# Low-part computation of the expert-weight split moved from VectorE to GpSimd in the mixer phase

A Trainium2 kernel in raw Bass, reviewed for correctness before it was run.

## The reference

~~~python
import numpy as np
import jax
import jax.numpy as jnp
def _softmax(x, axis=-1):
    return jax.nn.softmax(x, axis=axis)
def _gelu(x):
    return jax.nn.gelu(x, approximate=True)
def _silu(x):
    return jax.nn.silu(x)
def _sigmoid(x):
    return jax.nn.sigmoid(x)
def _layernorm(x, axis=-1, eps=1e-05):
    m = jnp.mean(x, axis=axis, keepdims=True)
    v = jnp.var(x, axis=axis, keepdims=True)
    return (x - m) / jnp.sqrt(v + eps)
def _scatter_add(tgt, idx, src, axis=0):
    return tgt.at[idx].add(src)
def _segment_sum(src, seg, n):
    return jax.ops.segment_sum(src, seg, n)
kernel_name = 'mk_xattn_ffn_d1_seqx_r4_145707'
def setup_inputs(seed: int=0):
    np.random.seed(seed)
    _w = jnp.asarray
    def _rec_inputs():
        import jax
        import jax.numpy as jnp
        _rk = jax.random.key(seed)
        x = -7.109e-05 + 0.9999 * jax.random.normal(jax.random.fold_in(_rk, 1), (4, 512, 512), jnp.float32)
        _lenS = 512 - jax.random.randint(jax.random.fold_in(_rk, 7), (4,), 0, max(1, 512 // 4) + 1, jnp.int32)
        _lenS2 = 512 - jax.random.randint(jax.random.fold_in(_rk, 8), (4,), 0, max(1, 512 // 4) + 1, jnp.int32)
        _ctx_2048P = jax.random.normal(jax.random.fold_in(_rk, 11), (4, 16, 512), jnp.float32)
        _ctx_2048c = jax.random.dirichlet(jax.random.fold_in(_rk, 511), 0.3 * jnp.ones((16,), jnp.float32), (4, 512))
        _ctx_2048t = jnp.einsum('bsk,bkd->bsd', _ctx_2048c, _ctx_2048P)
        _ctx_2048t = _ctx_2048t * jax.lax.rsqrt(jnp.mean(jnp.square(_ctx_2048t)) + 1e-12) * 0.953939
        ctx_2048 = -3.05549e-07 + 0.0199987 * (_ctx_2048t + 0.3 * jax.random.normal(jax.random.fold_in(_rk, 611), (4, 512, 512), jnp.float32))
        return (x, ctx_2048)
    x, ctx_2048 = _rec_inputs()
    def _L0_xattn_setup():
        import jax, jax.numpy as jnp
        import numpy as np
        FP8_MAX = 448.0
        ACT_EPS = 0.0001
        W_EPS = 1e-06
        BLK = 128
        def quant_dequant_act_1x128(x):
            E, M, K = x.shape
            xb = x.reshape(E, M, K // BLK, BLK)
            amax = jnp.max(jnp.abs(xb), axis=-1, keepdims=True)
            safe = jnp.maximum(amax, ACT_EPS)
            q = (xb * (FP8_MAX / safe)).astype(jnp.float8_e4m3fn)
            return (q.astype(jnp.float32) * (safe / FP8_MAX)).reshape(E, M, K)
        def quant_dequant_weight_128x128(w):
            E, N, K = w.shape
            wb = w.reshape(E, N // BLK, BLK, K // BLK, BLK)
            amax = jnp.max(jnp.abs(wb), axis=(2, 4), keepdims=True)
            safe = jnp.maximum(amax, W_EPS)
            q = (wb * (FP8_MAX / safe)).astype(jnp.float8_e4m3fn)
            return (q.astype(jnp.float32) * (safe / FP8_MAX)).reshape(E, N, K)
        key = jax.random.key(seed)
        kx, kw = jax.random.split(key)
        E, M, K, N = (8, 1024, 512, 512)
        x = jax.random.normal(kx, (E, M, K), dtype=jnp.float32)
        weight = jax.random.normal(kw, (E, N, K), dtype=jnp.float32) * 0.02
        return {'x': x, 'weight': weight}
    _L0_xattn_all = _L0_xattn_setup()
    _L0_xattn_in = {k: v for k, v in _L0_xattn_all.items() if k in ()}
    del _L0_xattn_all
    def _L0_ffn_setup():
        import jax, jax.numpy as jnp
        import numpy as np
        ROPE_THETA = 1000000.0
        TOP_K = 2
        def rmsnorm(x, w, eps=1e-06):
            xf = x.astype(jnp.float32)
            n = jax.lax.rsqrt(jnp.mean(xf * xf, axis=-1, keepdims=True) + eps)
            return (xf * n).astype(x.dtype) * w
        def rope_tables(seq_len, head_dim):
            freqs = 1.0 / ROPE_THETA ** (jnp.arange(0, head_dim, 2, dtype=jnp.float32) / head_dim)
            t = jnp.arange(seq_len, dtype=jnp.float32)
            f = jnp.outer(t, freqs)
            return (jnp.cos(f), jnp.sin(f))
        def apply_rope(x, cos, sin):
            half = x.shape[-1] // 2
            x1, x2 = (x[..., :half], x[..., half:])
            c = cos[None, None]
            s = sin[None, None]
            return jnp.concatenate([x1 * c - x2 * s, x2 * c + x1 * s], axis=-1)
        key = jax.random.key(seed)
        ks = jax.random.split(key, 8)
        B, S, D = (2, 512, 512)
        Hq, Hkv, hd = (16, 4, 128)
        E, I = (8, 352)
        sc = 0.02
        return {'hidden': jax.random.normal(ks[0], (B, S, D), jnp.float32), 'attn_norm_w': jnp.ones((D,), jnp.float32), 'q_w': jax.random.normal(ks[1], (Hq * hd, D), jnp.float32) * sc, 'k_w': jax.random.normal(ks[2], (Hkv * hd, D), jnp.float32) * sc, 'v_w': jax.random.normal(ks[3], (Hkv * hd, D), jnp.float32) * sc, 'o_w': jax.random.normal(ks[4], (D, Hq * hd), jnp.float32) * sc, 'q_norm_w': jnp.ones((hd,), jnp.float32), 'k_norm_w': jnp.ones((hd,), jnp.float32), 'ffn_norm_w': jnp.ones((D,), jnp.float32), 'gate_w': jax.random.normal(ks[5], (E, D), jnp.float32) * sc, 'wg': jax.random.normal(ks[6], (E, I, D), jnp.float32) * sc, 'wu': jax.random.normal(ks[7], (E, I, D), jnp.float32) * sc, 'wd': jax.random.normal(jax.random.fold_in(key, 99), (E, D, I), jnp.float32) * sc}
    _L0_ffn_all = _L0_ffn_setup()
    _L0_ffn_in = {k: v for k, v in _L0_ffn_all.items() if k in ('attn_norm_w', 'q_w', 'k_w', 'v_w', 'o_w', 'q_norm_w', 'k_norm_w', 'ffn_norm_w', 'gate_w', 'wg', 'wu', 'wd')}
    del _L0_ffn_all
    return {'x': x, 'ctx_2048': ctx_2048, 'L0_ffn_attn_norm_w': _L0_ffn_in['attn_norm_w'], 'L0_ffn_q_w': _L0_ffn_in['q_w'], 'L0_ffn_k_w': _L0_ffn_in['k_w'], 'L0_ffn_v_w': _L0_ffn_in['v_w'], 'L0_ffn_o_w': _L0_ffn_in['o_w'], 'L0_ffn_q_norm_w': _L0_ffn_in['q_norm_w'], 'L0_ffn_k_norm_w': _L0_ffn_in['k_norm_w'], 'L0_ffn_ffn_norm_w': _L0_ffn_in['ffn_norm_w'], 'L0_ffn_gate_w': _L0_ffn_in['gate_w'], 'L0_ffn_wg': _L0_ffn_in['wg'], 'L0_ffn_wu': _L0_ffn_in['wu'], 'L0_ffn_wd': _L0_ffn_in['wd']}
def reference(x, ctx_2048, L0_ffn_attn_norm_w, L0_ffn_q_w, L0_ffn_k_w, L0_ffn_v_w, L0_ffn_o_w, L0_ffn_q_norm_w, L0_ffn_k_norm_w, L0_ffn_ffn_norm_w, L0_ffn_gate_w, L0_ffn_wg, L0_ffn_wu, L0_ffn_wd):
    import jax
    import jax.numpy as jnp
    def _L0_xattn_ref(x, weight):
        import jax, jax.numpy as jnp
        import numpy as np
        FP8_MAX = 448.0
        ACT_EPS = 0.0001
        W_EPS = 1e-06
        BLK = 128
        def quant_dequant_act_1x128(x):
            E, M, K = x.shape
            xb = x.reshape(E, M, K // BLK, BLK)
            amax = jnp.max(jnp.abs(xb), axis=-1, keepdims=True)
            safe = jnp.maximum(amax, ACT_EPS)
            q = (xb * (FP8_MAX / safe)).astype(jnp.float8_e4m3fn)
            return (q.astype(jnp.float32) * (safe / FP8_MAX)).reshape(E, M, K)
        def quant_dequant_weight_128x128(w):
            E, N, K = w.shape
            wb = w.reshape(E, N // BLK, BLK, K // BLK, BLK)
            amax = jnp.max(jnp.abs(wb), axis=(2, 4), keepdims=True)
            safe = jnp.maximum(amax, W_EPS)
            q = (wb * (FP8_MAX / safe)).astype(jnp.float8_e4m3fn)
            return (q.astype(jnp.float32) * (safe / FP8_MAX)).reshape(E, N, K)
        xq = quant_dequant_act_1x128(x)
        wq = quant_dequant_weight_128x128(weight)
        return jnp.einsum('emk,enk->emn', xq, wq)
    def _L0_ffn_ref(hidden, attn_norm_w, q_w, k_w, v_w, o_w, q_norm_w, k_norm_w, ffn_norm_w, gate_w, wg, wu, wd):
        import jax, jax.numpy as jnp
        import numpy as np
        ROPE_THETA = 1000000.0
        TOP_K = 2
        def rmsnorm(x, w, eps=1e-06):
            xf = x.astype(jnp.float32)
            n = jax.lax.rsqrt(jnp.mean(xf * xf, axis=-1, keepdims=True) + eps)
            return (xf * n).astype(x.dtype) * w
        def rope_tables(seq_len, head_dim):
            freqs = 1.0 / ROPE_THETA ** (jnp.arange(0, head_dim, 2, dtype=jnp.float32) / head_dim)
            t = jnp.arange(seq_len, dtype=jnp.float32)
            f = jnp.outer(t, freqs)
            return (jnp.cos(f), jnp.sin(f))
        def apply_rope(x, cos, sin):
            half = x.shape[-1] // 2
            x1, x2 = (x[..., :half], x[..., half:])
            c = cos[None, None]
            s = sin[None, None]
            return jnp.concatenate([x1 * c - x2 * s, x2 * c + x1 * s], axis=-1)
        B, S, D = hidden.shape
        hd = q_norm_w.shape[0]
        Hq = q_w.shape[0] // hd
        Hkv = k_w.shape[0] // hd
        n_rep = Hq // Hkv
        h = rmsnorm(hidden, attn_norm_w)
        q = (h @ q_w.T).reshape(B, S, Hq, hd)
        k = (h @ k_w.T).reshape(B, S, Hkv, hd)
        v = (h @ v_w.T).reshape(B, S, Hkv, hd)
        q = rmsnorm(q, q_norm_w).transpose(0, 2, 1, 3)
        k = rmsnorm(k, k_norm_w).transpose(0, 2, 1, 3)
        v = v.transpose(0, 2, 1, 3)
        cos, sin = rope_tables(S, hd)
        q = apply_rope(q, cos, sin)
        k = apply_rope(k, cos, sin)
        k = jnp.repeat(k, n_rep, axis=1)
        v = jnp.repeat(v, n_rep, axis=1)
        scale = 1.0 / jnp.sqrt(jnp.float32(hd))
        scores = jnp.einsum('bhqd,bhkd->bhqk', q, k) * scale
        causal = jnp.tril(jnp.ones((S, S), bool))
        scores = jnp.where(causal[None, None], scores, jnp.finfo(scores.dtype).min)
        attn = jnp.einsum('bhqk,bhkd->bhqd', jax.nn.softmax(scores, axis=-1), v)
        attn = attn.transpose(0, 2, 1, 3).reshape(B, S, Hq * hd)
        hidden = hidden + attn @ o_w.T
        h2 = rmsnorm(hidden, ffn_norm_w)
        T = B * S
        E = gate_w.shape[0]
        tok = h2.reshape(T, D)
        probs = jax.nn.softmax(tok @ gate_w.T, axis=-1)
        topv, topi = jax.lax.top_k(probs, TOP_K)
        topw = topv / (jnp.sum(topv, axis=-1, keepdims=True) + 1e-09)
        combine = jnp.zeros((T, E), tok.dtype).at[jnp.arange(T)[:, None], topi].set(topw)
        eg = jnp.einsum('td,eid->eti', tok, wg)
        eu = jnp.einsum('td,eid->eti', tok, wu)
        eo = jnp.einsum('eti,edi->etd', jax.nn.silu(eg) * eu, wd)
        moe_out = jnp.einsum('te,etd->td', combine, eo).reshape(B, S, D)
        return hidden + moe_out
    x = x + _L0_xattn_ref(_layernorm(x, axis=-1), ctx_2048)
    x = x + _L0_ffn_ref(_layernorm(x, axis=-1), L0_ffn_attn_norm_w, L0_ffn_q_w, L0_ffn_k_w, L0_ffn_v_w, L0_ffn_o_w, L0_ffn_q_norm_w, L0_ffn_k_norm_w, L0_ffn_ffn_norm_w, L0_ffn_gate_w, L0_ffn_wg, L0_ffn_wu, L0_ffn_wd)
    return x
_drawn_inputs = setup_inputs
def setup_inputs(seed=0):
    import zlib
    import numpy as np
    out = dict(_drawn_inputs(seed))
    spreads = {'L0_ffn_attn_norm_w': (1.0, 0.6),
     'L0_ffn_q_norm_w': (1.0, 0.6),
     'L0_ffn_k_norm_w': (1.0, 0.6),
     'L0_ffn_ffn_norm_w': (1.0, 0.6)}
    factors = {'L0_ffn_gate_w': 4.244, 'L0_ffn_wg': 3.793, 'L0_ffn_wu': 3.727, 'L0_ffn_wd': 3.713}
    for name, (base, spread) in spreads.items():
        noise = np.random.default_rng([zlib.crc32(name.encode()), seed]).standard_normal(out[name].shape)
        drawn = base * np.exp(spread * noise) if base else spread * noise
        out[name] = jnp.asarray(drawn.astype(out[name].dtype))
    for name, factor in factors.items():
        out[name] = (out[name] * factor).astype(out[name].dtype)
    return out
~~~

## The kernel before

This version passed the check below.

Parts that the change does not touch are left out, as marked.

~~~python
import concourse.bass as bass
from concourse import mybir
from contextlib import ExitStack
F32 = mybir.dt.float32
F32R = mybir.dt.float32r
BF16 = mybir.dt.bfloat16
U32 = mybir.dt.uint32
I32 = mybir.dt.int32
ALU = mybir.AluOpType
ACT = mybir.ActivationFunctionType
AX = mybir.AxisListType
B, S, D = 4, 512, 512
P = 128
NT = B * S // P
TT = S // P
KC = D // P
HD = 128
HQ, HKV = 16, 4
G = HQ // HKV
E, I = 8, 352
IC = -(-I // P)
IP = IC * P
CH = 512
FP8_MAX = 448.0
RSQRT_MAGIC = float(0x5F3759DF)
EXPONENT_BITS = 0x7F800000
FP8_LEAST_NORMAL = 2.0 ** -6
FP8_ROUND = 1.5 * 2.0 ** 20
SPLITS = ((0, 0), (0, 1), (1, 0))
ROW = D + 3
# ... lines 31 to 49 left out
def build(nc, x, ctxT, w_attn, wqkvo, qn, kn, cos, sin, w_ffn, gate, wexp, ident_d, mask_d, dispf_d, disph_d, out):
    with ExitStack() as ctx:
        ident = ctx.enter_context(nc.sbuf_tensor("ident", [P, P], F32))
        logits = ctx.enter_context(nc.sbuf_tensor("logits", [P, NT, E], F32))
        wx_dram = nc.dram_tensor("wx_scratch", (E, 2, P, ECOLS), F32, kind="Internal").ap()
        row_dram = nc.dram_tensor("row_scratch", (B * S, ROW), F32, kind="Internal").ap()
        wcolf, extra = ctx.enter_context(nc.sbuf_tensor("wcolf", [P, KC], F32)), ctx.enter_context(nc.sbuf_tensor("extra", [P, NT, 3], F32))
        last_acc = ctx.enter_context(nc.sbuf_tensor("last_acc", [P, TT, D], F32))
        x2_saved, hid_added = ctx.enter_context(nc.semaphore("x2_saved")), ctx.enter_context(nc.semaphore("hid_added"))
        mixer(nc, x, ctxT, w_attn, wqkvo, wexp, wx_dram, qn, kn, cos, sin, w_ffn, gate, ident_d, mask_d, ident, logits, wcolf, extra, last_acc, x2_saved, hid_added,
              row_dram, out)
        we = ctx.enter_context(nc.sbuf_tensor("we", [P, RING_WE * 2 * ECOLS], F32R))
        ecum = ctx.enter_context(nc.sbuf_tensor("ecum", [P, E], I32))
        gu_in, dn_in = ([ctx.enter_context(nc.semaphore(f"{n}{i}")) for i in range(RING_WE)] for n in ("gu_in", "dn_in"))
# ... lines 64 to 70 left out
        idg, ids, eoff, eneed = (ctx.enter_context(nc.sbuf_tensor(n, [P, NTP], I32)) for n in ("idg", "ids", "eoff", "eneed"))
        first, second = (ctx.enter_context(nc.sbuf_tensor(n, [P, NTP], F32)) for n in ("first", "second"))
        xg = [ctx.enter_context(nc.sbuf_tensor(f"xg{i}", [P, ROW], F32)) for i in range(NG)]
        x_in = [ctx.enter_context(nc.semaphore(f"xg_in{i}")) for i in range(NG)]
        dispatch(nc, dispf_d, disph_d, load_expert, logits, idg, ids, first, second, eoff, eneed, ecum, extra, xg, x_in, x2_saved, row_dram, out)
        experts(nc, load_expert, we, gu_in, dn_in, ident, idg, ids, first, second, eoff, eneed, ecum, xg, x_in, last_acc, hid_added, row_dram, out)
FILL = {(0, 1): (('u', 4),),
# ... lines 78 to 88 left out
FRONT = ({(0, 1): (('cm', 0), ('cs', 0)),
# ... lines 90 to 117 left out
FRONT_FIRST = ({}, {}, {(3, 3): [("ht", 3)]}, {})
ROUTE = {(0, 1): (('rs', 0), ('rs', 1)),
# ... lines 120 to 126 left out
ROUTE_FIRST = {(3, 3): [("rl", 3)]}
SPLIT_Q = {(2, 1): (('wq', 0), ('wq', 1), ('wq', 2)),
           (3, 1): (('wq', 3), ('wq', 4), ('wq', 5))}
SPLIT_O = {(0, 1): (('wo', 0),),
           (1, 1): (('wo', 1), ('wo', 2), ('wo', 3))}
SPLIT_E = [(0, 2), (0, 3), (1, 1), (1, 2), (1, 3), (2, 1), (2, 2), (2, 3), (3, 1), (3, 2)]
FIRST_E = 5
GU = 2 * I
ECOLS = KC * GU + IC * D
PIECES = [(k * GU + u * I, I, k) for k in range(KC) for u in range(2)] + [(KC * GU + n * IP, IP, None) for n in range(IC * D // IP)]
NPIECE = E * len(PIECES)
RING_E = 2
NIT = B * HKV
NORM_STEPS = 4
NEWTON_STEPS = 11
RING_X = 3
RING_W = 3
RAW = ([("q", j, c) for j in range(3) for c in range(6)] + [("o", 0, c) for c in range(G)] + [("q", 3, c) for c in range(6)]
       + [("o", j, c) for j in range(1, HKV) for c in range(G)])
NRAW = len(RAW)
RING_A = 6
LAG = 2
# ... lines 149 to 173 left out
def mixer(nc, x, ctxT, w_attn, wqkvo, wexp, wx_dram, qn, kn, cos, sin, w_ffn, gate_d, ident_d, mask_d, ident, logits, wcolf, extra, last_acc,
          x2_saved, hid_added, row_dram, out):
    with ExitStack() as ctx:
        def sb(name, shape, dt=F32):
            return ctx.enter_context(nc.sbuf_tensor(name, shape, dt))
        def sem(name):
            return ctx.enter_context(nc.semaphore(name))
        NCH, QKV = 10, 6
        R = G * HD + HD
        H = HD // 2
        KEYS = [(q + 1) * P for q in range(TT)]
        P_AT = [sum(KEYS[:q]) for q in range(TT)]
        QS = [S - j * P for j in range(TT)]
        PT_AT = [sum(QS[:j]) for j in range(TT)]
        ws_dram = nc.dram_tensor("ws_scratch", (HKV, 2, P, NCH * CH), F32, kind="Internal").ap()
# ... lines 189 to 199 left out
        r = sb("r", [P, TT, R])
        qT = [sb(f"qT_{n}", [P, G, S], F32R) for n in ("hi", "lo")]
        kT = [[sb(f"kT{i}_{n}", [P, S], F32R) for n in ("hi", "lo")] for i in range(2)]
        v = [sb(f"v{i}", [P, TT, HD]) for i in range(LAG + 1)]
        prob = [sb(f"prob{i}", [P, sum(KEYS)]) for i in range(LAG + 1)]
        pT = sb("pT", [P, sum(QS)])
        aT = [sb(f"aT_{n}", [P, RING_A, S], F32R) for n in ("hi", "lo")]
        ssum, rn = sb("ssum", [P, TT, G + 1]), sb("rn", [P, TT, G + 1])
        n1, n2, n15 = (sb(n, [P, TT * (G + 1)]) for n in ("n1", "n2", "n15"))
        nscale = [sb(f"nscale{i}", [P, TT, G]) for i in range(2)]
        bias, total, rtotal = sb("bias", [P, G * TT]), sb("total", [P, G * TT]), sb("rtotal", [P, G * TT])
        NB = KC * TT
# ... lines 212 to 224 left out
        rms_in, rms = sb("rms_in", [P, TT]), extra[:, :, 0]
        tables_at = prob[1]
        cos_sb, sin_sb = tables_at[:, 0:TT * H], tables_at[:, TT * H:2 * TT * H]
        hrow = {"q": tables_at[:, 4 * HD:5 * HD], "k": tables_at[:, 5 * HD:6 * HD]}
        wneg = {"q": tables_at[:, 6 * HD:6 * HD + H], "k": tables_at[:, 6 * HD + H:7 * HD]}
        zero = tables_at[:, 7 * HD:7 * HD + H]
        bank = [ctx.enter_context(nc.psum_tensor(f"bank{i}", [P, S], F32)) for i in range(8)]
        AUX, SC, PT, PV = 2, 3, 5, 7
        TR = (PT, PT + 1, AUX, PT, AUX)
        FIRST_T, FIRST_P = (PT, PT + 1, AUX, PV), (0, 1, SC, SC + 1)
        const_in, table_in, table_step = sem("const_in"), sem("table_in"), sem("table_step")
        stage_in = [sem(f"stage_in{i}") for i in range(RING_W)]
        wq_in, wkv_in, wo_in = ([sem(f"{n}{i}") for i in range(2)] for n in ("wq_in", "wkv_in", "wo_in"))
        q_saved, kv_saved, o_saved = ([sem(f"{n}{i}") for i in range(2)] for n in ("q_saved", "kv_saved", "o_saved"))
        ehi_saved, elo_saved = [sem(f"ehi_saved{i}") for i in range(RING_E)], [sem(f"elo_saved{i}") for i in range(RING_W)]
        exp_hi, exp_lo = sem("exp_hi"), sem("exp_lo")
        wqkv_hi, wqkv_lo, wo_hi, wo_lo = sem("wqkv_hi"), sem("wqkv_lo"), sem("wo_hi"), sem("wo_lo")
        projq, projkv = sem("projq"), sem("projkv")
        q_squared, kv_squared = sem("q_squared"), sem("kv_squared")
        q_rotated, kv_rotated, rope_added, k_ready = sem("q_rotated"), sem("kv_rotated"), sem("rope_added"), sem("k_ready")
        qk_tr, qk_hi, qk_lo = sem("qk_tr"), sem("qk_hi"), sem("qk_lo")
        scored, biased, exp_done, inverted = sem("scored"), sem("biased"), sem("exp_done"), sem("inverted")
        prob_ready, prob3_ready, norm_seed, norm_done, pool_own = (sem(n) for n in ("prob_ready", "prob3_ready", "norm_seed", "norm_done", "pool_own"))
        pt_tr, pt_copied, pv_step = sem("pt_tr"), sem("pt_copied"), sem("pv_step")
        at_hi, at_lo, o_done, o_added = sem("at_hi"), sem("at_lo"), sem("o_done"), sem("o_added")
        dve_own = sem("dve_own")
        x_in, c_in = [sem(f"x_in{t}") for t in range(TT)], [sem(f"c_in{k}") for k in range(KC)]
        camax_done, callmax_done, cinv_ready, cv_ready, cr_ready, cd_ready = (sem(n) for n in (
            "camax_done", "callmax_done", "cinv_ready", "cv_ready", "cr_ready", "cd_ready"))
        norm1_ready, xhat_ready, ainv_ready, xv_ready, xr_ready, xd_ready = (sem(n) for n in (
            "norm1_ready", "xhat_ready", "ainv_ready", "xv_ready", "xr_ready", "xd_ready"))
# ... lines 256 to 264 left out
        def wqkv(j, i):
            return aT[i] if j == 0 else w[i]
        def wq(j, i, k):
            return wqkv(j, i)[:, k, :]
        def wkv(j, i, k):
# ... lines 270 to 274 left out
        def tr_bank(f, t):
            return bank[AUX] if f else bank[FIRST_T[t]]
        def wo(i, h):
            return w[i][:, QKV + h, :]
        def pieces(c):
# ... lines 280 to 283 left out
        def _(sp):
# ... lines 285 to 297 left out
            def load_raw(n):
                kind, j, c = RAW[n]
                if n >= RING_W:
# ... lines 301 to 303 left out
                    else:
                        sp.wait_ge(wo_lo, G * oj + oc + 1)
                sp.dma_start(stage[n % RING_W], wqkvo[j, c if kind == "q" else QKV + c, :, :]).then_inc(stage_in[n % RING_W], 16)
            def load_exp(m):
                n = NRAW + m
                if m < RING_W:
                    sp.wait_ge(wo_lo, NIT - RING_W + m + 1)
                else:
                    sp.wait_ge(elo_saved[n % RING_W], 16 * ((m - RING_W) // RING_W + 1))
                e, (at, cols, _) = m // len(PIECES), PIECES[m % len(PIECES)]
                sp.dma_start(stage[n % RING_W][:, 0:cols], wexp[e, :, at:at + cols]).then_inc(stage_in[n % RING_W], 16)
            def save_exp(m):
                e, (at, cols, _) = m // len(PIECES), PIECES[m % len(PIECES)]
                sp.wait_ge(exp_hi, m + 1)
                sp.dma_start(wx_dram[e, 0, :, at:at + cols], ehi[m % RING_E][:, 0:cols].bitcast(F32)).then_inc(ehi_saved[m % RING_E], 16)
                sp.wait_ge(exp_lo, m + 1)
                sp.dma_start(wx_dram[e, 1, :, at:at + cols], stage[(NRAW + m) % RING_W][:, 0:cols]).then_inc(elo_saved[(NRAW + m) % RING_W], 16)
            def save_split(g, lo, hi, saved):
                for i in range(2):
                    sp.dma_start(ws_dram[g, i, :, lo * CH:hi * CH], (wqkv(g, i) if hi <= QKV else w[i])[:, lo:hi, :].rearrange("p c n -> p (c n)").bitcast(F32)).then_inc(saved[i], 16)
            def load_split(g, lo, hi, saved, landed):
                for i in range(2):
                    sp.wait_ge(saved[i], 16 * HKV if lo >= QKV else 16 * (HKV - 1))
                    if g == 0 and hi <= QKV:
                        sp.wait_ge(first_saved[i], 32)
                    sp.dma_start(w[i][:, lo:hi, :].rearrange("p c n -> p (c n)").bitcast(F32), ws_dram[g, i, :, lo * CH:hi * CH]).then_inc(landed[i], 16)
            def load_q(j):
                sp.wait_ge(projq, TT * j)
# ... lines 332 to 366 left out
            for it in range(NIT):
# ... lines 368 to 386 left out
                for h in range(G):
                    for place in range(1, 4):
                        for kind, m in units(it, h, place):
                            if kind == "ew":
                                save_exp(m)
                                if m + RING_W < NPIECE:
                                    load_exp(m + RING_W)
                        if (h, place) == (0, 3) and g == 2 and b + 1 < B:
                            save_x1(b + 1)
# ... lines 396 to 405 left out
                if it == FIRST_E - 1:
                    for m in range(RING_W):
                        load_exp(m)
            save_x2(B - 1)
            sp.wait_ge(x1_saved, 16 * TT * B)
            for i in range(RING_E):
                sp.wait_ge(ehi_saved[i], 16 * ((NPIECE - i + RING_E - 1) // RING_E))
            for i in range(RING_W):
                sp.wait_ge(elo_saved[i], 16 * ((NPIECE - (i - NRAW) % RING_W + RING_W - 1) // RING_W))
        @block.gpsimd
        def _(pool):
            def column_maxima(f):
                pool.wait_ge(camax_done, KC * (f + 1))
                nc.gpsimd.partition_all_reduce(camaxall[:, :], camax[:, :], P, bass.bass_isa.ReduceOp.max).then_inc(callmax_done, 1)
            def add_hidden(b):
                pool.wait_ge(x1_saved, 16 * TT * (b + 1))
                pool.wait_ge(o_added, TT * HKV * (b + 1))
                pool.dma_start(out[b * S:(b + 1) * S, :].rearrange("(t p) d -> p t d", p=P), acc[b % RING_X][:, :, :], accum_op=ALU.add).then_inc(hid_added, 16)
            def add_rope(j, t):
                if j == 0:
                    pool.wait_ge(kv_rotated, t + 1)
                    nc.gpsimd.tensor_tensor(r[:, t, G * HD:R], r[:, t, G * HD:R], rot[t % 2][:, G * HD:R], ALU.add).then_inc(rope_added, 1)
                    return
                pool.wait_ge(kv_rotated, TT * j + t + 1)
                nc.gpsimd.tensor_tensor(r[:, t, :], r[:, t, :], rot[t % 2][:, :], ALU.add).then_inc(rope_added, 1)
            def add_first(t):
                pool.wait_ge(q_rotated, t + 1)
                nc.gpsimd.tensor_tensor(r[:, t, 0:G * HD], r[:, t, 0:G * HD], rot[t % 2][:, 0:G * HD], ALU.add).then_inc(first_added, 1)
            def newton(j):
                own = Steps(pool, pool_own, 1 + NEWTON_STEPS * (j - 1))
                y, half = rn[:, :, :].rearrange("p t h -> p (t h)"), ssum[:, :, :].rearrange("p t h -> p (t h)")
                pool.wait_ge(norm_seed, j + 1)
                for i in range(3):
                    own.chain(nc.gpsimd.tensor_tensor(n1[:, :], y, y, ALU.mult))
                    own.chain(nc.gpsimd.tensor_tensor(n2[:, :], n1[:, :], half, ALU.mult))
                    own.chain(nc.gpsimd.tensor_tensor(n1[:, :], n15[:, :], n2[:, :], ALU.subtract))
                    if i < 2:
                        own.chain(nc.gpsimd.tensor_tensor(y, y, n1[:, :], ALU.mult))
                nc.gpsimd.tensor_tensor(y, y, n1[:, :], ALU.mult).then_inc(norm_done, 1)
                assert own.n == NEWTON_STEPS
            def normalise(it, h, q):
                pool.wait_ge(inverted, 16 * it + 4 * h + q + 1)
                p = prob[(G * it + h) % (LAG + 1)][:, P_AT[q]:P_AT[q] + KEYS[q]]
                nc.gpsimd.tensor_tensor(p, p, rtotal[:, 4 * h + q:4 * h + q + 1].broadcast_to([P, KEYS[q]]), ALU.mult).then_inc(prob_ready, 1)
            def tables():
                pool.wait_ge(table_in, 16 * 3)
                pool.wait_ge(const_in, 16 * 6)
                pool.wait_ge(cr_ready, KC)
                nc.gpsimd.tensor_copy(mask[:, :], mask_sb[:, :])
                nc.gpsimd.memset(zero, 0.0).then_inc(table_step, 1)
                pool.wait_ge(table_step, 1)
                for n in "qk":
                    nc.gpsimd.tensor_tensor(wneg[n], zero, hrow[n][:, H:HD], ALU.subtract).then_inc(table_step, 1)
                pool.wait_ge(table_step, 3)
                c3, s3 = cos_sb.rearrange("p (t h) -> p t h", h=H), sin_sb.rearrange("p (t h) -> p t h", h=H)
                for n in "qk":
                    for a in range(2):
                        sl = slice(a * H, (a + 1) * H)
                        other = hrow[n][:, 0:H] if a else wneg[n]
                        nc.gpsimd.tensor_tensor(tab[n, "c"][:, :, sl], c3, hrow[n][:, sl].unsqueeze(1).broadcast_to([P, TT, H]), ALU.mult).then_inc(table_step, 1)
                        nc.gpsimd.tensor_tensor(tab[n, "s"][:, :, sl], s3, other.unsqueeze(1).broadcast_to([P, TT, H]), ALU.mult).then_inc(table_step, 1)
            nc.gpsimd.memset(n15[:, :], 1.5).then_inc(pool_own, 1)
            tables()
            for t in range(TT):
                add_first(t)
            for t in range(TT):
                add_rope(0, t)
            for it in range(NIT):
                b, g = divmod(it, HKV)
                work = {"kv": lambda t: add_rope(it + 1, t), "n": lambda _: newton(it + 1), "cm": lambda _: column_maxima(b + 1)}
                if g == 1 and b:
                    add_hidden(b - 1)
                for h in range(G):
                    normalise(it, h, 0)
                    normalise(it, h, 1)
                    for kind, i in units(it, h, 1):
                        if kind in work:
                            work[kind](i)
                    normalise(it, h, 2)
                    for place in (2, 3):
                        for kind, i in units(it, h, place):
                            if kind in work:
                                work[kind](i)
        @block.tensor
        def _(pe):
# ... lines 491 to 554 left out
            def route(rb, t):
# ... lines 556 to 559 left out
                last.then_inc(rl_done, 1)
            def project(j, t, kv):
                b = j // HKV
                if j == 0:
# ... lines 564 to 566 left out
                if t == 0 and j < HKV:
                    pe.wait_ge(wqkv_lo, QKV * j + (QKV if kv else KC))
                elif t == 0:
                    for i in range(2):
                        pe.wait_ge(wkv_in[i] if kv else wq_in[i], 16 * (j - HKV + 1))
                need(pe, kv_rotated if kv else q_rotated, TT * j + t if j else t - 1)
                if t == 0:
# ... lines 574 to 577 left out
                for k in range(KC):
                    for n, (a, c) in enumerate(SPLITS):
                        last = nc.tensor.matmul(o, hT[a][:, k, t * P:(t + 1) * P], wkv(j, c, k) if kv else wq(j, c, k),
                                                start=(k == 0 and n == 0), stop=(k == KC - 1 and n == 2))
                last.then_inc(projkv if kv else projq, 1)
            def transpose_qk(j, i):
                it = j - 1
# ... lines 585 to 710 left out
        def _(act):
# ... lines 712 to 760 left out
            def hi_qkv(j, c):
                n = RAW.index(("q", j, c))
                act.wait_ge(stage_in[n % RING_W], 16 * (n // RING_W + 1))
                if j >= 2:
                    act.wait_ge(projq if c < KC else projkv, TT * j)
# ... lines 766 to 769 left out
            def hi_o(j, c):
                n = RAW.index(("o", j, c))
                act.wait_ge(stage_in[n % RING_W], 16 * (n // RING_W + 1))
                need(act, o_done, TT * j)
                need(act, o_saved[0], 16 * j)
                nc.scalar.activation(w[0][:, QKV + c, :], stage[n % RING_W], ACT.Copy).then_inc(wo_hi, 1)
            def hi_exp(m):
                n, (_, cols, k) = NRAW + m, PIECES[m % len(PIECES)]
                act.wait_ge(stage_in[n % RING_W], 16 * (n // RING_W + 1))
                if m == 0:
                    act.wait_ge(table_in, 16 * 3)
                if m >= RING_E:
                    act.wait_ge(ehi_saved[m % RING_E], 16 * (m // RING_E))
                o, i = ehi[m % RING_E][:, 0:cols], stage[n % RING_W][:, 0:cols]
                if k is None:
                    nc.scalar.activation(o, i, ACT.Copy).then_inc(exp_hi, 1)
                else:
                    nc.scalar.activation(o, i, ACT.Copy, scale=wcolf[:, k:k + 1]).then_inc(exp_hi, 1)
            def square_rows(rb, t):
                act.wait_ge(o_added, TT * (HKV * (rb + 1) - 1) + t + 1)
# ... lines 790 to 924 left out
        def _(dve):
# ... lines 926 to 958 left out
            def first_spread():
                dve.wait_ge(cm_turned, 1)
                nc.vector.tensor_reduce(cmx[:, :], bank[PV][0:NB, 0:P], AX.X, ALU.max).then_inc(cm_row, 1)
                dve.wait_ge(cm_row, 1)
                nc.vector.tensor_copy(cmb[:, :], cmx[:, :].broadcast_to([NB, P])).then_inc(cm_spread, 1)
            def round_fp8(z):
                own.chain(nc.vector.tensor_scalar(xm[:, :].bitcast(U32), z.bitcast(U32), EXPONENT_BITS, None, ALU.bitwise_and))
# ... lines 966 to 1020 left out
            def lo_h(f, t):
                dve.wait_ge(hhi_ready, TT * f + t + 1)
                sl = slice(t * P, (t + 1) * P)
                nc.vector.tensor_tensor(hT[1][:, :, sl], tr_bank(f, t)[:, :].rearrange("p (k n) -> p k n", n=P), hT[0][:, :, sl].bitcast(F32),
                                        ALU.subtract).then_inc(hlo_ready, 1)
            def lo_qkv(j, c):
                n = RAW.index(("q", j, c))
                dve.wait_ge(wqkv_hi, QKV * j + c + 1)
                if j >= 2:
                    dve.wait_ge(q_saved[1] if c < KC else kv_saved[1], 16 * (j - 1))
                for sl, scale_w in pieces(c):
                    last = nc.vector.scalar_tensor_tensor(wqkv(j, 1)[:, c, sl], stage[n % RING_W][:, sl], scale_w, wqkv(j, 0)[:, c, sl].bitcast(F32),
                                                          ALU.mult, ALU.subtract)
                last.then_inc(wqkv_lo, 1)
            def lo_o(j, c):
                n = RAW.index(("o", j, c))
                dve.wait_ge(wo_hi, G * j + c + 1)
                need(dve, o_saved[1], 16 * j)
                nc.vector.tensor_tensor(w[1][:, QKV + c, :], stage[n % RING_W], w[0][:, QKV + c, :].bitcast(F32),
                                        ALU.subtract).then_inc(wo_lo, 1)
            def lo_exp(m):
                n, (_, cols, k) = NRAW + m, PIECES[m % len(PIECES)]
                dve.wait_ge(exp_hi, m + 1)
                o, i, hi = raw[n % RING_W][:, 0:cols], stage[n % RING_W][:, 0:cols], ehi[m % RING_E][:, 0:cols].bitcast(F32)
                if k is None:
                    nc.vector.tensor_tensor(o, i, hi, ALU.subtract).then_inc(exp_lo, 1)
                else:
                    nc.vector.scalar_tensor_tensor(o, i, wcolf[:, k:k + 1], hi, ALU.mult, ALU.subtract).then_inc(exp_lo, 1)
            def route_norm(rb):
                dve.wait_ge(squared, TT * (rb + 1))
                rows = slice(rb * TT, (rb + 1) * TT)
                own.chain(nc.vector.tensor_scalar(rms_in[:, :], rms_in[:, :], 1.0 / D, 1e-6, ALU.mult, ALU.add))
                rsqrt(nc, own.chain, rms[:, rows], rms_in[:, :], t1[:, :], t2[:, :])
                dve.sem_inc(rms_ready, 1)
            def keep_logits(rb, t):
                n = TT * rb + t
                dve.wait_ge(rl_done, n + 1)
                nc.vector.tensor_scalar(logits[:, n, :], bank[AUX][:, 0:E], extra[:, n, 0:1], None, ALU.mult).then_inc(lg_ready, 1)
            def rotate(j, t, kv):
                n, at, heads, name = (kv_bank(j, t)[:, 0:HD], G * HD, 1, "k") if kv else (q_bank(j, t)[:, :], 0, G, "q")
                src = n.rearrange("p (h d) -> p h d", h=heads)
                if kv:
                    dve.wait_ge(kv_squared, TT * j + t + 1)
                    if j == 0:
# ... lines 1065 to 1075 left out
                c, s = tab[name, "c"][:, t, :], tab[name, "s"][:, t, :]
                nc.vector.tensor_tensor(o, src, c.unsqueeze(1).broadcast_to([P, heads, HD]), ALU.mult)
                nc.vector.tensor_tensor(o2[:, :, 0:H], src[:, :, H:HD], s[:, 0:H].unsqueeze(1).broadcast_to([P, heads, H]), ALU.mult)
                last = nc.vector.tensor_tensor(o2[:, :, H:HD], src[:, :, 0:H], s[:, H:HD].unsqueeze(1).broadcast_to([P, heads, H]), ALU.mult)
                last.then_inc(kv_rotated if kv else q_rotated, 1)
            def rest_kv(j, t):
                rotate(j, t, True)
            def start_norms(j):
                b = j // HKV
                flat, u = ssum[:, :, :].rearrange("p t h -> p (t h)"), n1[:, :]
                own.chain(nc.vector.scalar_tensor_tensor(ssum[:, :, :], ssum[:, :, :], 0.5 / HD,
                                                         hms[:, b * TT:(b + 1) * TT].unsqueeze(2).broadcast_to([P, TT, G + 1]), ALU.mult, ALU.add))
                own.chain(nc.vector.tensor_scalar(u.bitcast(U32), flat.bitcast(U32), 1, None, ALU.logical_shift_right))
                nc.vector.tensor_scalar(rn[:, :, :].rearrange("p t h -> p (t h)").bitcast(I32), u.bitcast(I32), -1.0,
# ... lines 1090 to 1098 left out
            def apply_norms(j):
                dve.wait_ge(norm_done, j + 1)
                dve.wait_ge(rope_added, TT * (j + 1))
                k = r[:, :, G * HD:R]
                nc.vector.tensor_tensor(k, k, rn[:, :, G:G + 1].broadcast_to([P, TT, HD]), ALU.mult).then_inc(k_ready, 1)
                own.chain(nc.vector.tensor_scalar(nscale[j % 2][:, :, :], rn[:, :, 0:G], -HD ** -0.5, None, ALU.mult))
            def maxima(it, h, q):
# ... lines 1106 to 1117 left out
            def lo_attn(s):
                dve.wait_ge(at_hi, s + 1)
                if s == 0:
                    dve.wait_ge(first_saved[1], 32)
                nc.vector.tensor_tensor(aT[1][:, s % RING_A, :], bank[PV][:, :], aT[0][:, s % RING_A, :].bitcast(F32), ALU.subtract).then_inc(at_lo, 1)
            def lo_qk(j, i):
                dve.wait_ge(qk_hi, (G + 1) * j + i + 1)
                hi, lo = (kT[j % 2][0][:, :], kT[j % 2][1][:, :]) if i == 0 else (qT[0][:, i - 1, :], qT[1][:, i - 1, :])
                nc.vector.tensor_tensor(lo, bank[TR[i]][:, :], hi.bitcast(F32), ALU.subtract).then_inc(qk_lo, 1)
            def add_output(o, t):
                dve.wait_ge(o_done, TT * o + t + 1)
# ... lines 1129 to 1146 left out
            dve.wait_ge(const_in, 16 * 6)
            for c in range(RING_W):
                lo_qkv(0, c)
            for t in range(TT):
                add_product(0, t)
            sum_norm(0)
            lo_qkv(0, 3)
            for t in range(TT):
                lo_h(0, t)
            hidden_norm(0)
            lo_qkv(0, 4)
            lo_qkv(0, 5)
            dve.wait_ge(table_in, 16 * 3)
            nc.vector.tensor_tensor(gate[:, :, :], gate[:, :, :], wcolf[:, :].unsqueeze(2).broadcast_to([P, KC, E]), ALU.mult).then_inc(gate_ready, 1)
            dve.wait_ge(table_step, 11)
            for t in range(TT):
                rotate(0, t, False)
                lo_qkv(1, t)
            for t in range(TT):
                rest_kv(0, t)
            start_norms(0)
            first_norms()
            apply_norms(0)
            for i in range(G):
                lo_qk(0, i)
            lo_qkv(1, 4)
            lo_qkv(1, 5)
            for it in range(NIT):
                b, g = divmod(it, HKV)
                work = {"q": lambda t: rotate(it + 1, t, False), "kv": lambda t: rest_kv(it + 1, t), "o": lambda t: add_output(it - 1, t),
                        "t": lambda i: lo_qk(it + 1, i), "u": lambda i: lo_qk(it, i),
                        "n": lambda _: start_norms(it + 1), "m": lambda _: apply_norms(it + 1),
                        "xb": lambda t: rows_stats(b + 1, t), "xn": lambda _: rows_norm(b + 1), "xa": lambda t: row_scales(b + 1, t),
                        "xr": lambda t: round_rows(b + 1, t), "cm": lambda _: ctx_maxima(b + 1), "cs": lambda _: ctx_scales(b + 1),
                        "cr": lambda k: round_ctx(b + 1, k), "xp": lambda t: add_product(b + 1, t), "yn": lambda _: sum_norm(b + 1),
                        "yr": lambda _: hidden_norm(b + 1), "ht": lambda t: lo_h(b + 1, t),
                        "rn": lambda _: route_norm(b - 1), "rl": lambda t: keep_logits(b - 1, t),
                        "wq": lambda c: lo_qkv(it + 2, c), "wo": lambda c: lo_o(it - 1, c), "ew": lo_exp}
                def fill(h, place):
                    for kind, i in units(it, h, place):
                        if kind in work:
                            work[kind](i)
                for h in range(G):
                    s = G * it + h - LAG
                    maxima(it, h, 0)
                    maxima(it, h, 1)
                    invert(it, h, 0)
                    invert(it, h, 1)
                    maxima(it, h, 2)
                    fill(h, 1)
                    invert(it, h, 2)
                    maxima(it, h, 3)
                    fill(h, 2)
# ... lines 1200 to 1209 left out
            nc.vector.tensor_tensor(logits[:, NT - TT:NT, :], bank[PV][:, 0:TT * E].rearrange("p (t e) -> p t e", e=E),
                                    rms[:, NT - TT:NT].unsqueeze(2).broadcast_to([P, TT, E]), ALU.mult).then_inc(lg_ready, TT)
            dve.wait_ge(lg_ready, NT)
NTILE = B * S * 2 // P + E - 1
NTP = 40
RING_WE = 4
ROUND23 = 1.5 * 2.0 ** 23
NG = 4
EARLY = 2
def dispatch(nc, dispf_d, disph_d, load_expert, logits, idg, ids, first, second, eoff, eneed, ecum, extra, xg, x_in, x2_saved, row_dram, out):
    with ExitStack() as ctx:
        def sb(name, shape, dt=F32):
            return ctx.enter_context(nc.sbuf_tensor(name, shape, dt))
        def sem(name):
            return ctx.enter_context(nc.semaphore(name))
        JT = 2 * NT
# ... lines 1226 to 1243 left out
        pos = ctx.enter_context(nc.psum_tensor("pos", [P, E * NT], F32))
        tot = ctx.enter_context(nc.psum_tensor("tot", [P, E], F32))
        rps = ctx.enter_context(nc.psum_tensor("rps", [P, 2 * NTP], F32))
# ... lines 1247 to 1266 left out
        def _(pool):
            nc.gpsimd.memset(zrow[:, :], 0.0).then_inc(zeroed, 1)
            nc.gpsimd.memset(onesb[:, :], 1.0).then_inc(consts, 1)
            nc.gpsimd.memset(one8[:, :], 1.0).then_inc(consts, 1)
            pool.wait_ge(consts, 2)
            pool.wait_ge(extra_saved, 16)
# ... lines 1273 to 1277 left out
        def _(act):
            act.wait_ge(shifted, 1)
            nc.scalar.activation(prob[:, :, :], prob[:, :, :], ACT.Exp).then_inc(exped, 1)
            act.wait_ge(h_in, 16)
            nc.scalar.activation(iotas[:, :, :], iotab.unsqueeze(2).broadcast_to([P, P, JT]), ACT.Copy).then_inc(spread, 1)
            act.wait_ge(weighed, 2)
            act.dma_start(row_dram[:, RMS:ROW].rearrange("(t p) d -> p t d", p=P), extra[:, :, :]).then_inc(extra_saved, 16)
# ... lines 1285 to 1297 left out
        def _(dve):
            own = Steps(dve, own_sem)
            row = [P, NT, E]
            V = nc.vector
# ... lines 1302 to 1309 left out
            own.chain(V.tensor_reduce(top[:, :], logits[:, :, :], AX.X, ALU.max))
            V.tensor_tensor(prob[:, :, :], logits[:, :, :], wide(top), ALU.subtract).then_inc(shifted, 1)
            dve.wait_ge(exped, 1)
            own.chain(V.tensor_reduce(den[:, :], prob[:, :, :], AX.X, ALU.add))
# ... lines 1314 to 1320 left out
            own.chain(V.tensor_tensor_scan(incl[:, :], reset_f, chT[:, :], 0.0, ALU.mult, ALU.add))
            V.tensor_tensor(excl[:, :], incl[:, :], chT[:, :], ALU.subtract).then_inc(counted, 1)
            own.chain(V.tensor_tensor(den[:, :], best[0][:, :], best[1][:, :], ALU.add))
            own.chain(V.tensor_scalar(den[:, :], den[:, :], 1e-9, None, ALU.add))
# ... lines 1325 to 1353 left out
            for c in range(2):
                some = slice(c * NT, (c + 1) * NT)
                V.tensor_tensor(oh[:, :, some], iotas[:, :, some], lob[:, some].unsqueeze(1).broadcast_to([P, P, NT]), ALU.is_equal).then_inc(onehots, 1)
            own.chain(V.tensor_tensor(ge[:, :, :], tile_no.unsqueeze(2).broadcast_to([P, NTP, E]),
                                      cum[:, :].unsqueeze(1).broadcast_to([P, NTP, E]), ALU.is_ge))
# ... lines 1359 to 1376 left out
DISPF_COLS = 2 * E * NT + 2 + NTP
DISPH_COLS = 2 * P + 2 * NT + NTP * 2 * NT
def experts(nc, load_expert, we, gu_in, dn_in, ident, idg, ids, first, second, eoff, eneed, ecum, xg, x_in, last_acc, hid_added, row_dram, out):
    with ExitStack() as ctx:
        def sb(name, shape, dt=F32):
            return ctx.enter_context(nc.sbuf_tensor(name, shape, dt))
        def sem(name):
            return ctx.enter_context(nc.semaphore(name))
# ... lines 1385 to 1390 left out
        xtr = ctx.enter_context(nc.psum_tensor("xtr", [P, D], F32))
        gu = [[ctx.enter_context(nc.psum_tensor(f"gu{i}_{u}", [P, D], F32)) for u in range(2)] for i in range(2)]
        htr = ctx.enter_context(nc.psum_tensor("htr", [P, D], F32))
        dn = [ctx.enter_context(nc.psum_tensor(f"dn{i}", [P, D], F32)) for i in range(2)]
# ... lines 1395 to 1527 left out
        def _(dve):
            def lo_x(i):
# ... lines 1530 to 1532 left out
                nc.vector.tensor_tensor(xT[1][i % 2][:, :, :], xtr[:, :].rearrange("p (k n) -> p k n", n=P), xT[0][i % 2][:, :, :].bitcast(F32),
                                        ALU.subtract).then_inc(xT_ready, 1)
            def slot_weight(i):
                if i >= 2:
# ... lines 1537 to 1546 left out
            for i in range(NTILE):
# ... lines 1548 to 1557 left out
                nc.vector.tensor_tensor(hT[1][i % 2][:, :, :], htr[:, 0:IP].rearrange("p (c n) -> p c n", n=P), hT[0][i % 2][:, :, :].bitcast(F32),
                                        ALU.subtract).then_inc(hT_ready, 1)
                slot_weight(i)
def kernel(x, ctx_2048, L0_ffn_attn_norm_w, L0_ffn_q_w, L0_ffn_k_w, L0_ffn_v_w, L0_ffn_o_w, L0_ffn_q_norm_w, L0_ffn_k_norm_w,
# ... lines 1562 to 1586 left out
    dispf = np.concatenate([
        every * reset.reshape(1, -1), every * np.tile(E - np.arange(E, dtype=f), NT)[None, :], p[:, None], B * S + p[:, None],
# ... lines 1589 to 1604 left out
    args = [nc.dram_tensor(n, a.shape, mybir.dt.from_np(a.dtype), kind="ExternalInput").ap() for n, a in arrays.items()]
    out = nc.dram_tensor("out", (B * S + P, D), F32, kind="ExternalOutput").ap()
# ... lines 1607 to 1610 left out
~~~

## The change

The mixer splits the expert weights piece by piece into a float32r high part and a low remainder while attention runs, and saves both parts to DRAM for the expert phase. This version takes the remainder step, `lo_exp`, off the busy VectorE stream and runs it on GpSimd in the same fill slots. GpSimd gets no fused multiply-subtract here, so gate and up pieces are first scaled in place by the `wcolf` column. A new semaphore, `exp_scaled`, orders that product before the subtraction of the high part.

~~~diff
--- before.py
+++ after.py
@@ -236,9 +236,9 @@
         stage_in = [sem(f"stage_in{i}") for i in range(RING_W)]
         wq_in, wkv_in, wo_in = ([sem(f"{n}{i}") for i in range(2)] for n in ("wq_in", "wkv_in", "wo_in"))
         q_saved, kv_saved, o_saved = ([sem(f"{n}{i}") for i in range(2)] for n in ("q_saved", "kv_saved", "o_saved"))
         ehi_saved, elo_saved = [sem(f"ehi_saved{i}") for i in range(RING_E)], [sem(f"elo_saved{i}") for i in range(RING_W)]
-        exp_hi, exp_lo = sem("exp_hi"), sem("exp_lo")
+        exp_hi, exp_lo, exp_scaled = sem("exp_hi"), sem("exp_lo"), sem("exp_scaled")
         wqkv_hi, wqkv_lo, wo_hi, wo_lo = sem("wqkv_hi"), sem("wqkv_lo"), sem("wo_hi"), sem("wo_lo")
         projq, projkv = sem("projq"), sem("projkv")
         q_squared, kv_squared = sem("q_squared"), sem("kv_squared")
         q_rotated, kv_rotated, rope_added, k_ready = sem("q_rotated"), sem("kv_rotated"), sem("rope_added"), sem("k_ready")
@@ -430,8 +430,16 @@
                 nc.gpsimd.tensor_tensor(r[:, t, :], r[:, t, :], rot[t % 2][:, :], ALU.add).then_inc(rope_added, 1)
             def add_first(t):
                 pool.wait_ge(q_rotated, t + 1)
                 nc.gpsimd.tensor_tensor(r[:, t, 0:G * HD], r[:, t, 0:G * HD], rot[t % 2][:, 0:G * HD], ALU.add).then_inc(first_added, 1)
+            def lo_exp(m):
+                n, (_, cols, k) = NRAW + m, PIECES[m % len(PIECES)]
+                pool.wait_ge(exp_hi, m + 1)
+                o, i, hi = raw[n % RING_W][:, 0:cols], stage[n % RING_W][:, 0:cols], ehi[m % RING_E][:, 0:cols].bitcast(F32)
+                if k is not None:
+                    nc.gpsimd.tensor_tensor(i, i, wcolf[:, k:k + 1].broadcast_to([P, cols]), ALU.mult).then_inc(exp_scaled, 1)
+                    pool.wait_ge(exp_scaled, m // len(PIECES) * 2 * KC + m % len(PIECES) + 1)
+                nc.gpsimd.tensor_tensor(o, i, hi, ALU.subtract).then_inc(exp_lo, 1)
             def newton(j):
                 own = Steps(pool, pool_own, 1 + NEWTON_STEPS * (j - 1))
                 y, half = rn[:, :, :].rearrange("p t h -> p (t h)"), ssum[:, :, :].rearrange("p t h -> p (t h)")
                 pool.wait_ge(norm_seed, j + 1)
@@ -471,9 +479,9 @@
             for t in range(TT):
                 add_rope(0, t)
             for it in range(NIT):
                 b, g = divmod(it, HKV)
-                work = {"kv": lambda t: add_rope(it + 1, t), "n": lambda _: newton(it + 1), "cm": lambda _: column_maxima(b + 1)}
+                work = {"kv": lambda t: add_rope(it + 1, t), "n": lambda _: newton(it + 1), "cm": lambda _: column_maxima(b + 1), "ew": lo_exp}
                 if g == 1 and b:
                     add_hidden(b - 1)
                 for h in range(G):
                     normalise(it, h, 0)
@@ -1037,16 +1045,8 @@
                 dve.wait_ge(wo_hi, G * j + c + 1)
                 need(dve, o_saved[1], 16 * j)
                 nc.vector.tensor_tensor(w[1][:, QKV + c, :], stage[n % RING_W], w[0][:, QKV + c, :].bitcast(F32),
                                         ALU.subtract).then_inc(wo_lo, 1)
-            def lo_exp(m):
-                n, (_, cols, k) = NRAW + m, PIECES[m % len(PIECES)]
-                dve.wait_ge(exp_hi, m + 1)
-                o, i, hi = raw[n % RING_W][:, 0:cols], stage[n % RING_W][:, 0:cols], ehi[m % RING_E][:, 0:cols].bitcast(F32)
-                if k is None:
-                    nc.vector.tensor_tensor(o, i, hi, ALU.subtract).then_inc(exp_lo, 1)
-                else:
-                    nc.vector.scalar_tensor_tensor(o, i, wcolf[:, k:k + 1], hi, ALU.mult, ALU.subtract).then_inc(exp_lo, 1)
             def route_norm(rb):
                 dve.wait_ge(squared, TT * (rb + 1))
                 rows = slice(rb * TT, (rb + 1) * TT)
                 own.chain(nc.vector.tensor_scalar(rms_in[:, :], rms_in[:, :], 1.0 / D, 1e-6, ALU.mult, ALU.add))
@@ -1180,9 +1180,9 @@
                         "xr": lambda t: round_rows(b + 1, t), "cm": lambda _: ctx_maxima(b + 1), "cs": lambda _: ctx_scales(b + 1),
                         "cr": lambda k: round_ctx(b + 1, k), "xp": lambda t: add_product(b + 1, t), "yn": lambda _: sum_norm(b + 1),
                         "yr": lambda _: hidden_norm(b + 1), "ht": lambda t: lo_h(b + 1, t),
                         "rn": lambda _: route_norm(b - 1), "rl": lambda t: keep_logits(b - 1, t),
-                        "wq": lambda c: lo_qkv(it + 2, c), "wo": lambda c: lo_o(it - 1, c), "ew": lo_exp}
+                        "wq": lambda c: lo_qkv(it + 2, c), "wo": lambda c: lo_o(it - 1, c)}
                 def fill(h, place):
                     for kind, i in units(it, h, place):
                         if kind in work:
                             work[kind](i)
~~~

## The check

The check is the build for the chip, then a run in the instruction-level simulator with its race detector on. The run must end, and the outputs must be finite and agree with the reference within bounds. The ways it can end:

A. it passes
B. a data race: two accesses to the same memory (SBUF, PSUM or DRAM) that nothing orders, a PSUM bank conflict among them
C. a semaphore race: a wait that different increments can meet, or an increment or clear that is not ordered with a wait and can change what the wait sees
D. deadlock or hang: instructions wait on each other for ever, whether the build finds the cycle, the simulator stops, or the run times out
E. NaN or inf turns up in an output or on the way
F. wrong values: finite, but they differ from the reference by more than the check allows
G. a read of memory that was never written or still holds another tile's data, or an access out of bounds
H. the build refuses the kernel: no space, an operand or instruction that the hardware rules do not allow, or a check of the builder such as low-precision accumulation
I. the chip stops the program with an error

## The review, before the run

**Counts.** `IC` is 3 and `IP` is 384, so `PIECES` has 8 scaled entries followed by 4 unscaled ones, 12 per expert and `NPIECE` = 96. For piece j < 8 of expert e, the wait `m // len(PIECES) * 2 * KC + m % len(PIECES) + 1` is 8e + j + 1. That is exactly the number of `exp_scaled` increments so far. `exp_lo` still rises once per piece in slot order, and only GpSimd now raises it. GpSimd visits places 1, 2 and 3 in order, so the sequence of m is kept.

**Product then subtraction on GpSimd.** Both touch the same stage bytes on one engine. The `exp_scaled` wait separates them, which is safe.

**Stage ring (3 deep).**
- ACT reads `stage` before it raises `exp_hi`.
- GpSimd waits `exp_hi >= m + 1` before scaling in place, so the overwrite comes after ACT's read.
- The low save waits `exp_lo`, and the reload waits `elo_saved`. This ring is closed.
- The first three loads wait on `wo_lo`, which is unchanged.

**wcolf.** `tables()` waits `table_in` at 48 on GpSimd long before the first piece. Safe.

**ehi ring (2 deep): least trust.** ACT writes `ehi[m % RING_E]` in `hi_exp`. Two parties read it: the save DMA and `lo_exp`. The only explicit guard on reuse is `act.wait_ge(ehi_saved[m % RING_E], 16 * (m // RING_E))`, and it covers the DMA alone.

In `save_exp`, the DMA that raises `ehi_saved` is issued after `sp.wait_ge(exp_hi, m + 1)` but before `sp.wait_ge(exp_lo, m + 1)`. The finished save of piece m-2 therefore says nothing about `lo_exp(m-2)`. The `stage_in` wait of piece m reaches back through `load_exp(m)` and `elo_saved` to `lo_exp(m-3)`, one piece short.

With `lo_exp` on VectorE, the gap was probably covered by other traffic. VectorE produces the maxima and biases that ACT's exponentials wait for. A VectorE read two slots earlier therefore preceded ACT's next write by program order plus the `biased` waits.

On GpSimd that path is gone. The attention path from GpSimd back to ACT runs through `normalise`, `prob_ready`, the PE transposes and their later consumers. `prob` has `LAG + 1` buffers and `lo_attn` works on `G * it + h - LAG`, so this signal appears to arrive about two heads late.

Worked case at `FIRST_E = 5`, assuming one piece per `SPLIT_E` slot:
- Piece 0 is at (0,2), piece 1 at (0,3) and piece 2 at (1,1).
- `hi_exp(2)` writes `ehi[0]`. Its stage load has m < `RING_W`, so it waits on `wo_lo` and on no `exp_lo` at all.
- Its other wait is `ehi_saved[0] >= 16`, met by the DMA of piece 0's high part.
- `lo_exp(0)` reads `ehi[0]` on GpSimd after `normalise(5,0,2)`. The next GpSimd signal that could carry the order is `normalise(5,1,0)`, whose consumer comes later than ACT's slot (1,1).

Nothing visible orders that read before the write. In steady state, m at (1,3) against m-2 at (1,1) is open in the same way, inside one head. An ACT wait of `exp_lo >= m - 1` would close it. Some ACT and PE lines are not shown, so a tighter chain cannot be wholly ruled out.

**Deadlock.** GpSimd waits for ACT in the same slot. ACT's slot needs only earlier GpSimd work, such as `lo_exp(m-3)` and lagged `normalise` calls. SP's `exp_lo` wait is also in slot order. No cycle is found.

**Build rules.** All operands are in SBUF, which the Trainium skill's GPSIMD page requires. A float32r output from GpSimd is new in the lines shown and carries a small risk. One extra semaphore is unlikely to exhaust the 256 on the core, of which some are reserved.

**Numerics.** The product and subtraction compute the same remainder as the fused VectorE form. If the race corrupted a remainder it would show as wrong values, but the race detector should stop the run first. No unwritten read was found.

Chances: A 0.18, B 0.70, C 0.02, D 0.03, E 0.005, F 0.02, G 0.005, H 0.035, I 0.005.

Forecast: B

## The result

The version failed with a data race.

~~~text
RaceCondition: Single-core race (core 0)
WRITE(ehi0) without proper synchronization with prior op READ(ehi0) which is Pool instruction #178, but this WRITE is only synchronized with Pool instructions through #172.
Prior Instruction I-1349 :  PL TensorTensor wait:S[exp_scaled]>=1 out=[dt.float32r@stage1_set:[[512, 128], [1, 352]]] in=[dt.float32@stage1_set:[[512, 128], [1, 352]], dt.float32@ehi0_set:[[384, 128], [1, 352]]] op=AluOpType.subtract  update:S[exp_lo]++1
Current Instruction I-10006 : ACT Activation wait:S[ehi_saved0]>=16 out=[dt.float32r@ehi0_set:[[384, 128], [1, 352]]] in=[dt.float32@stage0_set:[[512, 128], [1, 352]], 0, dt.float32@wcolf_set+1:[[4, 128], [1, 1]], 0] func=ActivationFunctionType.Copy  update:S[exp_hi]++1
~~~

## The repair

A later version passed the same check. Against the failing version:

~~~diff
--- before.py
+++ after.py
@@ -782,18 +782,19 @@
                 need(act, o_saved[0], 16 * j)
                 nc.scalar.activation(w[0][:, QKV + c, :], stage[n % RING_W], ACT.Copy).then_inc(wo_hi, 1)
             def hi_exp(m):
                 n, (_, cols, k) = NRAW + m, PIECES[m % len(PIECES)]
                 act.wait_ge(stage_in[n % RING_W], 16 * (n // RING_W + 1))
                 if m == 0:
                     act.wait_ge(table_in, 16 * 3)
                 if m >= RING_E:
                     act.wait_ge(ehi_saved[m % RING_E], 16 * (m // RING_E))
+                    act.wait_ge(exp_lo, m - RING_E + 1)
                 o, i = ehi[m % RING_E][:, 0:cols], stage[n % RING_W][:, 0:cols]
                 if k is None:
                     nc.scalar.activation(o, i, ACT.Copy).then_inc(exp_hi, 1)
                 else:
                     nc.scalar.activation(o, i, ACT.Copy, scale=wcolf[:, k:k + 1]).then_inc(exp_hi, 1)
             def square_rows(rb, t):
                 act.wait_ge(o_added, TT * (HKV * (rb + 1) - 1) + t + 1)
                 act.wait_ge(xt_done, TT * min(rb + 3, B))
                 if rb:
~~~

## Why

**The two instructions.** The message names a GpSimd read and a later ScalarE write of `ehi0`.

- The read is a `subtract` that waits `S[exp_scaled]>=1`, so it is the subtraction in `lo_exp(0)`. The low part goes to `stage1`. `NRAW` is 18 + 4 + 6 + 12 = 40, and 40 % 3 = 1.
- The write waits `S[ehi_saved0]>=16`, which is `16 * (m // RING_E)` for m = 2. It reads `stage0` (42 % 3 = 0) and scales by `wcolf_set+1`, the column k = 1 of `PIECES[2]`. It is `hi_exp(2)`.

Pieces 0 and 2 share `ehi[0]`, and both accesses cover the same 352 columns.

**Why nothing orders them.** `hi_exp` guards the reuse of `ehi` with one line, `act.wait_ge(ehi_saved[m % RING_E], 16 * (m // RING_E))`. Of the two readers of piece m-2, that wait covers only the DMA that saved the high part. In `save_exp` this DMA is issued after `sp.wait_ge(exp_hi, m + 1)` and before `sp.wait_ge(exp_lo, m + 1)`. The save of piece 0 can therefore finish while `lo_exp(0)` still has to read `ehi[0]`.

The other waits do not help:

- `hi_exp(2)` also waits on `stage_in`. Its load has m < `RING_W`, so that load waits on `wo_lo` and on no `exp_lo`.
- For m ≥ 3 the stage reload waits on `elo_saved`, which reaches back to `lo_exp(m-3)`. The reader that matters is `lo_exp(m-2)`, so this path is one piece short.

The tool says the write is synchronized only through Pool instruction #172, while the read is #178. So some chain does tie ScalarE to GpSimd, but it stops short.

**What the change did.** `hi_exp` and `save_exp` are unchanged, so the explicit guard was already incomplete while `lo_exp` ran on VectorE. The earlier version passed, so an indirect order from VectorE to ScalarE must have covered that reader. Moving the reader to GpSimd lost that order. The lines shown do not pin down which chain it was. The maxima and biases that feed ScalarE's exponentials are a likely candidate.

**The repair.** The one added line is `act.wait_ge(exp_lo, m - RING_E + 1)`, inside `if m >= RING_E`. For m = 2 it asks for `exp_lo >= 1`, which is the completion of `lo_exp(0)`.

In general it asks for m − 1. `exp_lo` rises once per piece, only from GpSimd, in piece order, and on the subtraction that reads `ehi`. So m − 1 means pieces 0 to m − 2 have been read. This is a real dependency on the reader, so it cures the fault and does not merely silence the check.

It closes no cycle. `lo_exp(m-2)` needs `exp_hi >= m - 1`, which `hi_exp(m-2)` raised earlier in ScalarE's order. The other GpSimd work ahead of `lo_exp(m-2)` is not traced here, but the repaired version passed and so did not deadlock.

**What has nothing to do with it.**

- The `ehi_saved` wait must stay, because the save DMA is a second reader.
- The `exp_scaled` semaphore and its arithmetic are correct.
- The in-place product in `stage` is ordered after ScalarE's read by `exp_hi`.
- The float32r output from GpSimd was accepted.

**Not settled.** The evidence does not show which earlier instruction #172 is. It also does not show whether later pieces would have raced too, since the message reports only this pair.

## On a chip

Yes, it could do harm. The Trainium skill's "Trainium Architecture — The Big Picture" calls unsynchronized concurrent access to one memory a real hazard, and here ScalarE could overwrite `ehi[0]` with piece 2 while GpSimd still subtracts piece 0, which would save a wrong low part for expert weights, with nothing in the lines shown to report it. Whether real timing lets ScalarE get ahead that far is not shown (not run on a chip).

## The review in hindsight

The review forecast the right letter and named the exact pair, `lo_exp(0)` against `hi_exp(2)` on `ehi[0]`.

The deciding step was to list both readers of `ehi` and ask which of them the reuse wait covers: "it covers the DMA alone". It then noticed that the high save is issued before SP waits on `exp_lo`. It followed the stage ring far enough to find that path "one piece short", and it saw that the first three loads bypass even that. Its suggested wait, `exp_lo >= m - 1`, is the repair.

One step was looser than the rest. It says "The next GpSimd signal that could carry the order is `normalise(5,1,0)`". GpSimd also runs `add_rope` and `newton` from its fill slots, and these raise `rope_added` and `norm_done`, on which VectorE waits. Those signals were not ruled out one by one. The slots also rested on the assumption of one piece per `SPLIT_E` slot. The conclusion did lean on both points, and the tool's message bore it out.

## What to carry to other kernels

When work moves from one engine to another, list every buffer it reads and find the wait that orders each of those reads before the buffer is next overwritten. A ring slot with two readers needs its overwrite ordered after both, since the completion of a save DMA says nothing about a compute engine's read of the same slot unless the DMA was issued after that read had completed. A reuse guard that passed before may have rested on an indirect order from the old engine. Compare the reach of each remaining path with the ring depth: here the stage ring of three reached back to piece m-3, and the ring of two needed piece m-2.
